# Start-up path reworked: contiguous first-batch loads, an early half-chunk of weights, a zero-padded first rank update and single-copy factor stacks for the first batches

A Trainium2 kernel in raw Bass, reviewed for correctness before it was run.

## The reference

~~~python
import numpy as np
import jax
import jax.numpy as jnp
def _softmax(x, axis=-1):
    return jax.nn.softmax(x, axis=axis)
def _gelu(x):
    return jax.nn.gelu(x, approximate=True)
def _silu(x):
    return jax.nn.silu(x)
def _sigmoid(x):
    return jax.nn.sigmoid(x)
def _layernorm(x, axis=-1, eps=1e-05):
    m = jnp.mean(x, axis=axis, keepdims=True)
    v = jnp.var(x, axis=axis, keepdims=True)
    return (x - m) / jnp.sqrt(v + eps)
def _scatter_add(tgt, idx, src, axis=0):
    return tgt.at[idx].add(src)
def _segment_sum(src, seg, n):
    return jax.ops.segment_sum(src, seg, n)
kernel_name = 'mk_cond_resid_d1_seqx_r2_cf21ce'
def setup_inputs(seed: int=0):
    np.random.seed(seed)
    _w = jnp.asarray
    def _rec_inputs():
        import jax
        import jax.numpy as jnp
        _rk = jax.random.key(seed)
        x = -0.0003929 + 0.9999 * jax.random.normal(jax.random.fold_in(_rk, 1), (32, 512, 512), jnp.float32)
        _lenS = 512 - jax.random.randint(jax.random.fold_in(_rk, 7), (32,), 0, max(1, 512 // 4) + 1, jnp.int32)
        _lenS2 = 512 - jax.random.randint(jax.random.fold_in(_rk, 8), (32,), 0, max(1, 512 // 4) + 1, jnp.int32)
        fside_Bx1x1024x16_0 = 0.00222621 + 0.99962 * jax.random.normal(jax.random.fold_in(_rk, 11), (32, 1, 512, 16), jnp.float32)
        cond_1024 = -0.00745576 + 0.997402 * jax.random.normal(jax.random.fold_in(_rk, 12), (32, 512), jnp.float32)
        return (x, fside_Bx1x1024x16_0, cond_1024)
    x, fside_Bx1x1024x16_0, cond_1024 = _rec_inputs()
    def _L0_cond_setup():
        import jax, jax.numpy as jnp
        import numpy as np
        B, F_, IN, OUT, R = (32, 256, 512, 512, 16)
        key = jax.random.key(seed)
        ks = jax.random.split(key, 6)
        x = jax.random.normal(ks[0], (B, F_, IN), dtype=jnp.float32)
        u = jax.random.normal(ks[1], (B, 1, OUT, R), dtype=jnp.float32)
        v = jax.random.normal(ks[2], (B, 1, IN, R), dtype=jnp.float32)
        b = jax.random.normal(ks[3], (B, 1, OUT), dtype=jnp.float32)
        lim = 1.0 / np.sqrt(IN)
        W = jax.random.uniform(ks[4], (OUT, IN), minval=-lim, maxval=lim, dtype=jnp.float32)
        fc_bias = jax.random.uniform(ks[5], (OUT,), minval=-lim, maxval=lim, dtype=jnp.float32)
        return {'x': x, 'u': u, 'v': v, 'b': b, 'W': W, 'fc_bias': fc_bias}
    _L0_cond_all = _L0_cond_setup()
    _L0_cond_in = {k: v for k, v in _L0_cond_all.items() if k in ('W', 'fc_bias')}
    del _L0_cond_all
    return {'x': x, 'fside_Bx1x1024x16_0': fside_Bx1x1024x16_0, 'cond_1024': cond_1024, 'L0_cond_W': _L0_cond_in['W'], 'L0_cond_fc_bias': _L0_cond_in['fc_bias']}
def reference(x, fside_Bx1x1024x16_0, cond_1024, L0_cond_W, L0_cond_fc_bias):
    import jax
    import jax.numpy as jnp
    def _L0_cond_ref(x, u, v, b, W, fc_bias):
        import jax, jax.numpy as jnp
        import numpy as np
        B, F_, IN, OUT, R = (32, 256, 512, 512, 16)
        inch = x.shape[-1]
        r = v.shape[-1]
        z1 = jnp.einsum('bfi,bir->bfr', x, v[:, 0]) / inch
        z = jnp.einsum('bfr,bor->bfo', z1, u[:, 0]) / r
        y = jnp.einsum('bfi,oi->bfo', x, W) + fc_bias + z + b
        return jax.nn.gelu(y, approximate=False)
    x = x + _L0_cond_ref(x, fside_Bx1x1024x16_0, fside_Bx1x1024x16_0, cond_1024[:, None, :], L0_cond_W, L0_cond_fc_bias)
    return x
_drawn_inputs = setup_inputs
def setup_inputs(seed=0):
    import zlib
    import numpy as np
    out = dict(_drawn_inputs(seed))
    spreads = {}
    factors = {'fside_Bx1x1024x16_0': 8.0, 'L0_cond_fc_bias': 3.98}
    for name, (base, spread) in spreads.items():
        noise = np.random.default_rng([zlib.crc32(name.encode()), seed]).standard_normal(out[name].shape)
        drawn = base * np.exp(spread * noise) if base else spread * noise
        out[name] = jnp.asarray(drawn.astype(out[name].dtype))
    for name, factor in factors.items():
        out[name] = (out[name] * factor).astype(out[name].dtype)
    return out
~~~

## The kernel before

This version passed the check below.

~~~python
from contextlib import ExitStack
import concourse.bass as bass
from concourse import mybir
P = 128
UNROLL = 4
def cond_residual_kernel(nc, x_t, w_t, factors, cond, fc_bias, out_t):
    fp32 = mybir.dt.float32
    fp32r = mybir.dt.float32r
    ALU = mybir.AluOpType
    ACT = mybir.ActivationFunctionType
    BATCHES, FEATURES, ROWS = x_t.shape
    CHUNKS = FEATURES // P
    GROUPS = BATCHES // UNROLL
    RANK = factors.shape[0] // UNROLL
    UPDATE_SCALE = 1.0 / (FEATURES * RANK)
    X_SLOTS = UNROLL
    SLOTS = 2
    TILES = 2
    TILE = P // TILES
    STACK_DMAS = 5 * TILES
    HALF = CHUNKS // 2
    PIECEWISE = 2
    WARM_UPS = 5
    PHASES = ((0, 1), (2, 3), (1, 0), (3, 2))
    ctx = ExitStack()
    with ctx:
        def sb(name, shape, dt):
            return ctx.enter_context(nc.sbuf_tensor(name, shape, dt))
        def ps(name, shape, dt):
            return ctx.enter_context(nc.psum_tensor(name, shape, dt))
        def sem(name):
            return ctx.enter_context(nc.semaphore(name))
        base_w = sb("base_w", [P, CHUNKS, FEATURES], fp32)
        full_w = sb("full_w", [P, CHUNKS, FEATURES], fp32)
        w_high = [sb(f"w_high{s}", [P, CHUNKS, FEATURES], fp32r) for s in range(SLOTS)]
        w_low = [sb(f"w_low{s}", [P, CHUNKS, FEATURES], fp32r) for s in range(SLOTS)]
        x_in = [sb(f"x_in{s}", [P, CHUNKS, ROWS], fp32) for s in range(X_SLOTS)]
        x_high = [sb(f"x_high{s}", [P, CHUNKS, ROWS], fp32r) for s in range(SLOTS)]
        x_low = [sb(f"x_low{s}", [P, CHUNKS, ROWS], fp32r) for s in range(SLOTS)]
        result = [sb(f"result{s}", [P, CHUNKS, ROWS], fp32) for s in range(SLOTS)]
        f_first = sb("f_first", [RANK, FEATURES], fp32)
        f_parts = sb("f_parts", [UNROLL * RANK, GROUPS, 3, FEATURES], fp32)
        f_stack = [sb(f"f_stack{s}", [P, 2, FEATURES], fp32r) for s in range(SLOTS)]
        cond_sb = sb("cond_sb", [P, BATCHES, CHUNKS], fp32)
        fc_sb = sb("fc_sb", [P, CHUNKS], fp32)
        bias = sb("bias", [P, BATCHES * CHUNKS], fp32)
        idle = sb("idle", [P, ROWS], mybir.dt.bfloat16)
        idle_gelu = sb("idle_gelu", [P, 1], fp32)
        update = ps("update", [P, CHUNKS, FEATURES], fp32)
        y = [ps(f"y{m}", [P, ROWS], fp32) for m in range(CHUNKS)]
        f_first_loaded = sem("f_first_loaded")
        f_loaded = [sem("f_loaded_group0"), sem("f_loaded_rest")]
        bias_loaded = sem("bias_loaded")
        w_loaded = [sem(f"w_loaded{c}") for c in range(CHUNKS)]
        x_first_loaded = [sem(f"x_first_loaded{c}") for c in range(CHUNKS)]
        x_loaded = [sem(f"x_loaded{s}") for s in range(X_SLOTS)]
        f_high_ready = sem("f_high_ready")
        f_low_ready = sem("f_low_ready")
        stacked = [sem(f"stacked{s}") for s in range(SLOTS)]
        bias_ready = sem("bias_ready")
        idle_zeroed = sem("idle_zeroed")
        update_ready = sem("update_ready")
        full_w_ready = sem("full_w_ready")
        w_high_ready = sem("w_high_ready")
        w_low_ready = sem("w_low_ready")
        x_high_ready = sem("x_high_ready")
        x_low_ready = sem("x_low_ready")
        half_summed = sem("half_summed")
        y_ready = sem("y_ready")
        gelu_ready = sem("gelu_ready")
        result_ready = sem("result_ready")
        stored = [sem(f"stored{s}") for s in range(SLOTS)]
        def made(b):
            if isinstance(b, int) and b < PIECEWISE:
                return CHUNKS * (b + 1)
            return CHUNKS * PIECEWISE + b - (PIECEWISE - 1)
        def piecewise(t, j):
            return isinstance(t, int) and UNROLL * t + j < PIECEWISE
        def batch_chunks(dram, b, chunks):
            return dram[bass.ds(b, 1)].rearrange("a (p c) f -> p (a c) f", c=CHUNKS)[:, chunks, :]
        def groups(engine, step):
            for j in range(UNROLL):
                step(0, j)
            with engine.Fori(1, GROUPS - 1) as t:
                for j in range(UNROLL):
                    step(t, j)
            for j in range(UNROLL):
                step(GROUPS - 1, j)
        def is_first(t, j):
            return isinstance(t, int) and t == 0 and j == 0
        def is_last(t, j):
            return isinstance(t, int) and t == GROUPS - 1 and j == UNROLL - 1
        def is_whole(t, j):
            return piecewise(t, j) or is_last(t, j)
        def half_rows(half):
            return slice(half * TILE, (half + 1) * TILE)
        def next_batch(t, j):
            return t + (j + 1) // UNROLL, (j + 1) % UNROLL
        def previous_batch(t, j):
            return (t, j - 1) if j else (t - 1, UNROLL - 1)
        block = ctx.enter_context(nc.Block())
        @block.sync
        def _(sp):
            def load_x(t, j):
                sp.dma_start(x_in[j][:, :, :],
                             batch_chunks(x_t, UNROLL * t + j, slice(0, CHUNKS))).then_inc(x_loaded[j], 16)
            def stack_factors(t, j):
                parts = f_parts[j * RANK:(j + 1) * RANK, bass.ds(t, 1), :, :].rearrange("r a h i -> r (a h) i")
                slot = j % SLOTS
                high, low = parts[:, 0:1, :], parts[:, 1:2, :]
                for copy in range(TILES):
                    row = copy * TILE
                    for g, sides, pair in ((0, slice(0, 2), high.to_broadcast([RANK, 2, FEATURES])),
                                           (1, slice(0, 2), parts[:, 0:2, :]),
                                           (2, slice(0, 1), low), (2, slice(1, 2), high),
                                           (3, slice(0, 2), low.to_broadcast([RANK, 2, FEATURES]))):
                        sp.dma_start(f_stack[slot][row + g * RANK:row + (g + 1) * RANK, sides, :].bitcast(fp32),
                                     pair).then_inc(stacked[slot], 16)
            sp.dma_start(f_first[:, :], factors[0:RANK, 0, :]).then_inc(f_first_loaded, 16)
            for c in range(CHUNKS):
                sp.dma_start(base_w[:, c, :], w_t[:, c, :]).then_inc(w_loaded[c], 16)
            load_x(0, 1)
            sp.dma_start(cond_sb[:, :, :], cond).then_inc(bias_loaded, 16)
            sp.dma_start(fc_sb[:, :], fc_bias).then_inc(bias_loaded, 16)
            sp.wait_ge(f_low_ready, 1)
            stack_factors(0, 1)
            stack_factors(0, 2)
            sp.dma_start(f_parts[:, 1:GROUPS, 2, :], factors[:, 1:GROUPS, :]).then_inc(f_loaded[1], 16)
            for j in range(2, X_SLOTS):
                load_x(0, j)
            def step(t, j):
                b = UNROLL * t + j
                last_group = isinstance(t, int) and t == GROUPS - 1
                if not (last_group and j >= UNROLL - 3):
                    t3, j3 = t + (j + 3) // UNROLL, (j + 3) % UNROLL
                    sp.wait_ge(update_ready, made(b + 1))
                    stack_factors(t3, j3)
                parts = [slice(0, HALF), slice(HALF, CHUNKS)]
                if is_last(t, j):
                    parts[1:] = [slice(m, m + 1) for m in range(HALF, CHUNKS)]
                for n, part in enumerate(parts):
                    sp.wait_ge(result_ready, 2 * b + n + 1)
                    sp.dma_start(batch_chunks(out_t, b, part),
                                 result[j % SLOTS][:, part, :]).then_inc(stored[j % SLOTS], 16)
                if j == 0 and not last_group:
                    sp.wait_ge(f_low_ready, t + 2)
                if not last_group:
                    load_x(t + 1, j)
            groups(sp, step)
            sp.wait_ge(stored[0], 2 * 16 * BATCHES // SLOTS)
            sp.wait_ge(stored[1], 2 * 16 * BATCHES // SLOTS + 16 * (HALF - 1))
        @block.scalar
        def _(act):
            def split_factors(t):
                act.wait_ge(f_loaded[0 if isinstance(t, int) and t == 0 else 1], 16)
                nc.scalar.activation(f_parts[:, bass.ds(t, 1), 0, :].bitcast(fp32r),
                                     f_parts[:, bass.ds(t, 1), 2, :], ACT.Copy).then_inc(f_high_ready, 1)
            def split_x(t, j):
                act.wait_ge(x_loaded[j], 16 * (t + 1) if j else 16 * t)
                b = UNROLL * t + j
                if not (isinstance(t, int) and b < SLOTS):
                    act.wait_ge(y_ready, CHUNKS * (b - 1))
                nc.scalar.activation(x_high[j % SLOTS][:, :, :], x_in[j][:, :, :],
                                     ACT.Copy).then_inc(x_high_ready, 1)
            def split_w(t, j):
                act.wait_ge(full_w_ready, made(UNROLL * t + j))
                nc.scalar.activation(w_high[j % SLOTS][:, :, :], full_w[:, :, :],
                                     ACT.Copy).then_inc(w_high_ready, 1)
            def high_pieces(b, c):
                if b == 0:
                    act.wait_ge(x_first_loaded[c], 16)
                else:
                    act.wait_ge(x_loaded[b], 16)
                nc.scalar.activation(x_high[b][:, c, :], x_in[b][:, c, :], ACT.Copy).then_inc(x_high_ready, 1)
                act.wait_ge(full_w_ready, CHUNKS * b + c + 1)
                nc.scalar.activation(w_high[b][:, c, :], full_w[:, c, :], ACT.Copy).then_inc(w_high_ready, 1)
            def gelu(t, j, m):
                b = UNROLL * t + j
                act.wait_ge(y_ready, CHUNKS * b + (m if is_whole(t, j) else m // TILES * TILES + 1) + 1)
                if m == 0 and not (isinstance(t, int) and b < SLOTS):
                    act.wait_ge(stored[j % SLOTS], 2 * 16 * (UNROLL // SLOTS * t + j // SLOTS))
                if m == 0 and is_first(t, j):
                    act.wait_ge(bias_ready, 1)
                nc.scalar.activation(result[j % SLOTS][:, m, :], y[m][:, :], ACT.Gelu,
                                     bias=bias[:, bass.ds(b * CHUNKS + m, 1)]).then_inc(gelu_ready, 1)
            for c in range(CHUNKS):
                act.dma_start(x_in[0][:, c, :],
                              x_t[0].rearrange("(p c) f -> p c f", c=CHUNKS)[:, c, :]).then_inc(x_first_loaded[c], 16)
                if c == 0:
                    act.dma_start(f_parts[:, 0, 2, :], factors[:, 0, :]).then_inc(f_loaded[0], 16)
            act.wait_ge(idle_zeroed, 1)
            nc.scalar.activation(idle_gelu[:, :], idle[:, 0:1], ACT.Gelu)
            for c in range(CHUNKS):
                high_pieces(0, c)
                if c == 0:
                    split_factors(0)
            def step(t, j):
                b = UNROLL * t + j
                last_group = isinstance(t, int) and t == GROUPS - 1
                tn, jn = next_batch(t, j)
                tp, jp = previous_batch(t, j)
                if not is_first(t, j) and not is_whole(tp, jp):
                    for m in range(TILES, CHUNKS):
                        gelu(tp, jp, m)
                if piecewise(tn, jn):
                    for c in range(CHUNKS // 2):
                        high_pieces(b + 1, c)
                elif not is_last(t, j):
                    split_x(tn, jn)
                    split_w(tn, jn)
                for m in range(CHUNKS if is_whole(t, j) else TILES):
                    gelu(t, j, m)
                if piecewise(tn, jn):
                    for c in range(CHUNKS // 2, CHUNKS):
                        high_pieces(b + 1, c)
                if j == 0 and not last_group:
                    split_factors(t + 1)
            groups(act, step)
        @block.vector
        def _(dve):
            def low_part(out, whole, high, ready):
                nc.vector.tensor_tensor(out, whole, high.bitcast(fp32), ALU.subtract).then_inc(ready, 1)
            def full_weights(chunks):
                nc.vector.scalar_tensor_tensor(full_w[:, chunks, :], update[:, chunks, :], UPDATE_SCALE,
                                               base_w[:, chunks, :], ALU.mult, ALU.add).then_inc(full_w_ready, 1)
            def low_factors(t):
                dve.wait_ge(f_high_ready, t + 1)
                low_part(f_parts[:, bass.ds(t, 1), 1, :].bitcast(fp32r), f_parts[:, bass.ds(t, 1), 2, :],
                         f_parts[:, bass.ds(t, 1), 0, :], f_low_ready)
            def pieces(b, c):
                n, one = CHUNKS * b + c + 1, slice(c, c + 1)
                dve.wait_ge(update_ready, n)
                if b == 0:
                    dve.wait_ge(w_loaded[c], 16)
                else:
                    dve.wait_ge(w_high_ready, n - CHUNKS)
                    dve.wait_ge(w_low_ready, n - CHUNKS)
                full_weights(one)
                dve.wait_ge(x_high_ready, n)
                low_part(x_low[b][:, one, :], x_in[b][:, one, :], x_high[b][:, one, :], x_low_ready)
                dve.wait_ge(w_high_ready, n)
                low_part(w_low[b][:, one, :], full_w[:, one, :], w_high[b][:, one, :], w_low_ready)
            for c in range(CHUNKS):
                pieces(0, c)
                if c == 0:
                    low_factors(0)
            dve.wait_ge(bias_loaded, 2 * 16)
            nc.vector.tensor_tensor(bias[:, :].rearrange("p (b m) -> p b m", m=CHUNKS), cond_sb[:, :, :],
                                    fc_sb[:, :].rearrange("p (a m) -> p a m", a=1)
                                    .to_broadcast([P, BATCHES, CHUNKS]), ALU.add).then_inc(bias_ready, 1)
            def add_x(t, j, chunks):
                dve.wait_ge(gelu_ready, CHUNKS * (UNROLL * t + j) + chunks.stop)
                part = result[j % SLOTS][:, chunks, :]
                nc.vector.tensor_tensor(part, part, x_in[j][:, chunks, :], ALU.add).then_inc(result_ready, 1)
            def finish_previous(t, j):
                if not is_first(t, j):
                    add_x(*previous_batch(t, j), slice(HALF, CHUNKS))
                if j == 1 and not (isinstance(t, int) and t == GROUPS - 1):
                    low_factors(t + 1)
            def step(t, j):
                b = UNROLL * t + j
                tn, jn = next_batch(t, j)
                slot = jn % SLOTS
                if piecewise(tn, jn):
                    for c in range(CHUNKS):
                        pieces(b + 1, c)
                elif not is_last(t, j):
                    dve.wait_ge(update_ready, made(b + 1))
                    dve.wait_ge(w_high_ready, made(b))
                    dve.wait_ge(w_low_ready, made(b))
                    full_weights(slice(0, CHUNKS))
                if not piecewise(t, j):
                    finish_previous(t, j)
                if not is_last(t, j) and not piecewise(tn, jn):
                    dve.wait_ge(x_high_ready, made(b + 1))
                    low_part(x_low[slot][:, :, :], x_in[jn][:, :, :], x_high[slot][:, :, :], x_low_ready)
                    dve.wait_ge(w_high_ready, made(b + 1))
                    low_part(w_low[slot][:, :, :], full_w[:, :, :], w_high[slot][:, :, :], w_low_ready)
                if piecewise(t, j):
                    finish_previous(t, j)
                add_x(t, j, slice(0, HALF))
            groups(dve, step)
            for m in range(HALF, CHUNKS):
                add_x(GROUPS - 1, UNROLL - 1, slice(m, m + 1))
        @block.gpsimd
        def _(pool):
            nc.gpsimd.memset(idle[:, :], 0.0).then_inc(idle_zeroed, 1)
        @block.tensor
        def _(pe):
            def high_high(slot, m, c):
                nc.tensor.matmul(y[m][:, :], w_high[slot][:, c, m * P:(m + 1) * P], x_high[slot][:, c, :],
                                 start=(c == 0), stop=False)
            def high_low(slot, m, c):
                nc.tensor.matmul(y[m][:, :], w_high[slot][:, c, m * P:(m + 1) * P], x_low[slot][:, c, :],
                                 start=False, stop=False)
            def low_high(slot, m, c):
                mm = nc.tensor.matmul(y[m][:, :], w_low[slot][:, c, m * P:(m + 1) * P], x_high[slot][:, c, :],
                                      start=False, stop=(c == CHUNKS - 1))
                if c == CHUNKS - 1:
                    mm.then_inc(y_ready, 1)
            def half_product(w, x, half, m, c, first, last):
                rows = half_rows(half)
                return nc.tensor.matmul(y[m][:, :], w[rows, c, m * P:(m + 1) * P], x[rows, c, :],
                                        start=first, stop=last)
            def halves(b, slot, phase):
                tiles = PHASES[phase]
                opens = phase < CHUNKS // TILES
                if opens:
                    pe.wait_ge(gelu_ready, CHUNKS * (b - 1) + max(tiles) + 1)
                else:
                    pe.wait_ge(half_summed, CHUNKS * (b - PIECEWISE) + max(tiles) + 1)
                for c in range(CHUNKS):
                    for half, m in enumerate(tiles):
                        half_product(w_high[slot], x_high[slot], half, m, c, opens and c == 0, False)
                    for half, m in enumerate(tiles):
                        half_product(w_high[slot], x_low[slot], half, m, c, False, False)
                if phase == 0:
                    pe.wait_ge(w_low_ready, made(b))
                for c in range(CHUNKS):
                    for half, m in enumerate(tiles):
                        mm = half_product(w_low[slot], x_high[slot], half, m, c, False,
                                          not opens and c == CHUNKS - 1)
                        if c == CHUNKS - 1:
                            mm.then_inc(half_summed if opens else y_ready, 1)
            def piece(b, c):
                n = CHUNKS * b + c + 1
                if c == CHUNKS - 1:
                    pe.wait_ge(x_low_ready, n)
                    pe.wait_ge(w_low_ready, n)
                    for m in range(CHUNKS):
                        high_high(b, m, c)
                        high_low(b, m, c)
                        low_high(b, m, c)
                    return
                pe.wait_ge(x_high_ready, n)
                pe.wait_ge(w_high_ready, n)
                for m in range(CHUNKS):
                    if b > 0 and c == 0:
                        pe.wait_ge(gelu_ready, CHUNKS * (b - 1) + m + 1)
                    high_high(b, m, c)
                pe.wait_ge(x_low_ready, n)
                for m in range(CHUNKS):
                    high_low(b, m, c)
                pe.wait_ge(w_low_ready, n)
                for m in range(CHUNKS):
                    low_high(b, m, c)
            def first_update(c):
                nc.tensor.matmul(update[:, c, :], f_first[:, c * P:(c + 1) * P], f_first[:, :],
                                 start=True, stop=True).then_inc(update_ready, 1)
            def rank_update(t, j):
                slot = j % SLOTS
                b = UNROLL * t + j
                uses = UNROLL // SLOTS * t + (j // SLOTS + 1 if slot else j // SLOTS)
                pe.wait_ge(stacked[slot], 16 * STACK_DMAS * uses)
                pe.wait_ge(full_w_ready, made(b - 1))
                for c in range(CHUNKS):
                    rows = half_rows(c % TILES)
                    mm = nc.tensor.matmul(update[:, c, :], f_stack[slot][rows, 0, c * P:(c + 1) * P],
                                          f_stack[slot][rows, 1, :], start=True, stop=True)
                    if piecewise(t, j) or c == CHUNKS - 1:
                        mm.then_inc(update_ready, 1)
            pe.wait_ge(idle_zeroed, 1)
            for _ in range(WARM_UPS):
                nc.tensor.matmul(y[0][:, :], idle[:, 0:P], idle[:, :], start=True, stop=True)
            pe.wait_ge(f_first_loaded, 16)
            for c in range(CHUNKS - 1):
                first_update(c)
            for c in range(CHUNKS):
                if c == 1:
                    first_update(CHUNKS - 1)
                if c == CHUNKS // 2:
                    rank_update(0, 1)
                piece(0, c)
            def step(t, j):
                b = UNROLL * t + j
                slot = j % SLOTS
                if is_first(t, j):
                    return
                if piecewise(t, j):
                    for c in range(CHUNKS):
                        if c == CHUNKS // 2:
                            rank_update(*next_batch(t, j))
                        piece(b, c)
                    return
                if not is_last(t, j):
                    rank_update(*next_batch(t, j))
                pe.wait_ge(w_high_ready, made(b))
                pe.wait_ge(x_low_ready, made(b))
                if not is_last(t, j):
                    for phase in range(CHUNKS):
                        halves(b, slot, phase)
                    return
                for m in range(CHUNKS):
                    pe.wait_ge(gelu_ready, CHUNKS * (b - 1) + m + 1)
                    for c in range(CHUNKS):
                        high_high(slot, m, c)
                        high_low(slot, m, c)
                    if m == 0:
                        pe.wait_ge(w_low_ready, made(b))
                    for c in range(CHUNKS):
                        low_high(slot, m, c)
            groups(pe, step)
def kernel(x, fside_Bx1x1024x16_0, cond_1024, L0_cond_W, L0_cond_fc_bias):
    import numpy as np
    import concourse.bacc as bacc
    from concourse import mybir as _mybir
    from concourse.bass_utils import run_bass_kernel_spmd
    x = np.asarray(x)
    batches, rows, features = x.shape
    chunks = features // P
    rank = fside_Bx1x1024x16_0.shape[-1]
    x_t = np.ascontiguousarray(x.transpose(0, 2, 1))
    w_t = np.ascontiguousarray(np.asarray(L0_cond_W).reshape(P, chunks, P, chunks).transpose(2, 3, 1, 0)
                               .reshape(P, chunks, features))
    factors = np.asarray(fside_Bx1x1024x16_0).reshape(batches // UNROLL, UNROLL, P, chunks, rank)
    factors = np.ascontiguousarray(factors.transpose(1, 4, 0, 3, 2).reshape(UNROLL * rank, batches // UNROLL, features))
    cond = np.ascontiguousarray(np.asarray(cond_1024).reshape(batches, P, chunks).transpose(1, 0, 2))
    fc_bias = np.ascontiguousarray(np.asarray(L0_cond_fc_bias).reshape(P, chunks))
    nc = bacc.Bacc("TRN2", target_bir_lowering=False, num_devices=1)
    arrays = {"x_t": x_t, "w_t": w_t, "factors": factors, "cond": cond, "fc_bias": fc_bias}
    args = [nc.dram_tensor(name, a.shape, _mybir.dt.from_np(a.dtype), kind="ExternalInput").ap()
            for name, a in arrays.items()]
    out_t = nc.dram_tensor("out_t", x_t.shape, _mybir.dt.float32, kind="ExternalOutput").ap()
    cond_residual_kernel(nc, *args, out_t)
    got = run_bass_kernel_spmd(nc, [arrays], core_ids=[0])
    return np.ascontiguousarray(got.results[0]["out_t"].transpose(0, 2, 1))
~~~

## The change

The change shortens the time before the first product. Batch 0 of x and the weight chunks come from contiguous DRAM layouts in the order of use, and the first weight chunk is built in two halves so that the first two output tiles can start early. The first rank update contracts over all 128 rows with zeros in the unused ones, and its last two chunks move inside the first piece. Batches 1 and 2 need only one copy of the stacked factors, and batch 1's rank update takes over each `update` bank as soon as that bank has been read.

~~~diff
--- before.py
+++ after.py
@@ -2,9 +2,9 @@
 import concourse.bass as bass
 from concourse import mybir
 P = 128
 UNROLL = 4
-def cond_residual_kernel(nc, x_t, w_t, factors, cond, fc_bias, out_t):
+def cond_residual_kernel(nc, x_t, x_first, w_t, factors, cond, fc_bias, out_t):
     fp32 = mybir.dt.float32
     fp32r = mybir.dt.float32r
     ALU = mybir.AluOpType
     ACT = mybir.ActivationFunctionType
@@ -16,12 +16,13 @@
     X_SLOTS = UNROLL
     SLOTS = 2
     TILES = 2
     TILE = P // TILES
-    STACK_DMAS = 5 * TILES
+    PART_DMAS = 5
     HALF = CHUNKS // 2
     PIECEWISE = 2
-    WARM_UPS = 5
+    WARM_UPS = 2
+    EDGE = FEATURES // 2
     PHASES = ((0, 1), (2, 3), (1, 0), (3, 2))
     ctx = ExitStack()
     with ctx:
         def sb(name, shape, dt):
@@ -37,9 +38,9 @@
         x_in = [sb(f"x_in{s}", [P, CHUNKS, ROWS], fp32) for s in range(X_SLOTS)]
         x_high = [sb(f"x_high{s}", [P, CHUNKS, ROWS], fp32r) for s in range(SLOTS)]
         x_low = [sb(f"x_low{s}", [P, CHUNKS, ROWS], fp32r) for s in range(SLOTS)]
         result = [sb(f"result{s}", [P, CHUNKS, ROWS], fp32) for s in range(SLOTS)]
-        f_first = sb("f_first", [RANK, FEATURES], fp32)
+        f_first = sb("f_first", [P, FEATURES], fp32)
         f_parts = sb("f_parts", [UNROLL * RANK, GROUPS, 3, FEATURES], fp32)
         f_stack = [sb(f"f_stack{s}", [P, 2, FEATURES], fp32r) for s in range(SLOTS)]
         cond_sb = sb("cond_sb", [P, BATCHES, CHUNKS], fp32)
         fc_sb = sb("fc_sb", [P, CHUNKS], fp32)
@@ -48,8 +49,12 @@
         idle_gelu = sb("idle_gelu", [P, 1], fp32)
         update = ps("update", [P, CHUNKS, FEATURES], fp32)
         y = [ps(f"y{m}", [P, ROWS], fp32) for m in range(CHUNKS)]
         f_first_loaded = sem("f_first_loaded")
+        f_first_zeroed = sem("f_first_zeroed")
+        edge_w_loaded = sem("edge_w_loaded")
+        edge_full_w_ready = sem("edge_full_w_ready")
+        edge_w_high_ready = sem("edge_w_high_ready")
         f_loaded = [sem("f_loaded_group0"), sem("f_loaded_rest")]
         bias_loaded = sem("bias_loaded")
         w_loaded = [sem(f"w_loaded{c}") for c in range(CHUNKS)]
         x_first_loaded = [sem(f"x_first_loaded{c}") for c in range(CHUNKS)]
@@ -97,38 +102,47 @@
         def next_batch(t, j):
             return t + (j + 1) // UNROLL, (j + 1) % UNROLL
         def previous_batch(t, j):
             return (t, j - 1) if j else (t - 1, UNROLL - 1)
+        def in_whole(t, j):
+            return isinstance(t, int) and UNROLL * t + j <= PIECEWISE
+        def load_x(engine, t, j):
+            engine.dma_start(x_in[j][:, :, :],
+                             batch_chunks(x_t, UNROLL * t + j, slice(0, CHUNKS))).then_inc(x_loaded[j], 16)
         block = ctx.enter_context(nc.Block())
         @block.sync
         def _(sp):
-            def load_x(t, j):
-                sp.dma_start(x_in[j][:, :, :],
-                             batch_chunks(x_t, UNROLL * t + j, slice(0, CHUNKS))).then_inc(x_loaded[j], 16)
             def stack_factors(t, j):
                 parts = f_parts[j * RANK:(j + 1) * RANK, bass.ds(t, 1), :, :].rearrange("r a h i -> r (a h) i")
                 slot = j % SLOTS
                 high, low = parts[:, 0:1, :], parts[:, 1:2, :]
-                for copy in range(TILES):
+                for copy in range(1 if in_whole(t, j) else TILES):
                     row = copy * TILE
                     for g, sides, pair in ((0, slice(0, 2), high.to_broadcast([RANK, 2, FEATURES])),
                                            (1, slice(0, 2), parts[:, 0:2, :]),
                                            (2, slice(0, 1), low), (2, slice(1, 2), high),
                                            (3, slice(0, 2), low.to_broadcast([RANK, 2, FEATURES]))):
                         sp.dma_start(f_stack[slot][row + g * RANK:row + (g + 1) * RANK, sides, :].bitcast(fp32),
                                      pair).then_inc(stacked[slot], 16)
-            sp.dma_start(f_first[:, :], factors[0:RANK, 0, :]).then_inc(f_first_loaded, 16)
-            for c in range(CHUNKS):
-                sp.dma_start(base_w[:, c, :], w_t[:, c, :]).then_inc(w_loaded[c], 16)
-            load_x(0, 1)
+            def load_first_x(c):
+                sp.dma_start(x_in[0][:, c, :], x_first[c]).then_inc(x_first_loaded[c], 16)
+            sp.dma_start(f_first[P - RANK:P, :], factors[0:RANK, 0, :]).then_inc(f_first_loaded, 16)
+            load_first_x(0)
+            sp.dma_start(base_w[:, 0, 0:EDGE], w_t[0][:, 0:EDGE]).then_inc(edge_w_loaded, 16)
+            sp.dma_start(base_w[:, 0, EDGE:FEATURES], w_t[0][:, EDGE:FEATURES]).then_inc(w_loaded[0], 16)
+            for c in range(1, CHUNKS):
+                load_first_x(c)
+                sp.dma_start(base_w[:, c, :], w_t[c]).then_inc(w_loaded[c], 16)
+                if c == 1:
+                    sp.dma_start(f_parts[:, 0, 2, :], factors[:, 0, :]).then_inc(f_loaded[0], 16)
             sp.dma_start(cond_sb[:, :, :], cond).then_inc(bias_loaded, 16)
             sp.dma_start(fc_sb[:, :], fc_bias).then_inc(bias_loaded, 16)
             sp.wait_ge(f_low_ready, 1)
             stack_factors(0, 1)
+            load_x(sp, 0, 2)
             stack_factors(0, 2)
+            load_x(sp, 0, 3)
             sp.dma_start(f_parts[:, 1:GROUPS, 2, :], factors[:, 1:GROUPS, :]).then_inc(f_loaded[1], 16)
-            for j in range(2, X_SLOTS):
-                load_x(0, j)
             def step(t, j):
                 b = UNROLL * t + j
                 last_group = isinstance(t, int) and t == GROUPS - 1
                 if not (last_group and j >= UNROLL - 3):
@@ -144,9 +158,9 @@
                                  result[j % SLOTS][:, part, :]).then_inc(stored[j % SLOTS], 16)
                 if j == 0 and not last_group:
                     sp.wait_ge(f_low_ready, t + 2)
                 if not last_group:
-                    load_x(t + 1, j)
+                    load_x(sp, t + 1, j)
             groups(sp, step)
             sp.wait_ge(stored[0], 2 * 16 * BATCHES // SLOTS)
             sp.wait_ge(stored[1], 2 * 16 * BATCHES // SLOTS + 16 * (HALF - 1))
         @block.scalar
@@ -171,10 +185,17 @@
                     act.wait_ge(x_first_loaded[c], 16)
                 else:
                     act.wait_ge(x_loaded[b], 16)
                 nc.scalar.activation(x_high[b][:, c, :], x_in[b][:, c, :], ACT.Copy).then_inc(x_high_ready, 1)
+                rest = 0
+                if b == 0 and c == 0:
+                    act.wait_ge(edge_full_w_ready, 1)
+                    nc.scalar.activation(w_high[0][:, 0, 0:EDGE], full_w[:, 0, 0:EDGE],
+                                         ACT.Copy).then_inc(edge_w_high_ready, 1)
+                    rest = EDGE
                 act.wait_ge(full_w_ready, CHUNKS * b + c + 1)
-                nc.scalar.activation(w_high[b][:, c, :], full_w[:, c, :], ACT.Copy).then_inc(w_high_ready, 1)
+                nc.scalar.activation(w_high[b][:, c, rest:FEATURES], full_w[:, c, rest:FEATURES],
+                                     ACT.Copy).then_inc(w_high_ready, 1)
             def gelu(t, j, m):
                 b = UNROLL * t + j
                 act.wait_ge(y_ready, CHUNKS * b + (m if is_whole(t, j) else m // TILES * TILES + 1) + 1)
                 if m == 0 and not (isinstance(t, int) and b < SLOTS):
@@ -182,15 +203,11 @@
                 if m == 0 and is_first(t, j):
                     act.wait_ge(bias_ready, 1)
                 nc.scalar.activation(result[j % SLOTS][:, m, :], y[m][:, :], ACT.Gelu,
                                      bias=bias[:, bass.ds(b * CHUNKS + m, 1)]).then_inc(gelu_ready, 1)
-            for c in range(CHUNKS):
-                act.dma_start(x_in[0][:, c, :],
-                              x_t[0].rearrange("(p c) f -> p c f", c=CHUNKS)[:, c, :]).then_inc(x_first_loaded[c], 16)
-                if c == 0:
-                    act.dma_start(f_parts[:, 0, 2, :], factors[:, 0, :]).then_inc(f_loaded[0], 16)
             act.wait_ge(idle_zeroed, 1)
             nc.scalar.activation(idle_gelu[:, :], idle[:, 0:1], ACT.Gelu)
+            load_x(act, 0, 1)
             for c in range(CHUNKS):
                 high_pieces(0, c)
                 if c == 0:
                     split_factors(0)
@@ -219,28 +236,35 @@
         @block.vector
         def _(dve):
             def low_part(out, whole, high, ready):
                 nc.vector.tensor_tensor(out, whole, high.bitcast(fp32), ALU.subtract).then_inc(ready, 1)
-            def full_weights(chunks):
-                nc.vector.scalar_tensor_tensor(full_w[:, chunks, :], update[:, chunks, :], UPDATE_SCALE,
-                                               base_w[:, chunks, :], ALU.mult, ALU.add).then_inc(full_w_ready, 1)
+            def full_weights(chunks, start, stop, ready):
+                nc.vector.scalar_tensor_tensor(full_w[:, chunks, start:stop], update[:, chunks, start:stop], UPDATE_SCALE,
+                                               base_w[:, chunks, start:stop], ALU.mult, ALU.add).then_inc(ready, 1)
             def low_factors(t):
                 dve.wait_ge(f_high_ready, t + 1)
                 low_part(f_parts[:, bass.ds(t, 1), 1, :].bitcast(fp32r), f_parts[:, bass.ds(t, 1), 2, :],
                          f_parts[:, bass.ds(t, 1), 0, :], f_low_ready)
             def pieces(b, c):
                 n, one = CHUNKS * b + c + 1, slice(c, c + 1)
+                rest = 0
                 dve.wait_ge(update_ready, n)
+                if b == 0 and c == 0:
+                    dve.wait_ge(edge_w_loaded, 16)
+                    full_weights(one, 0, EDGE, edge_full_w_ready)
+                    rest = EDGE
                 if b == 0:
                     dve.wait_ge(w_loaded[c], 16)
                 else:
                     dve.wait_ge(w_high_ready, n - CHUNKS)
                     dve.wait_ge(w_low_ready, n - CHUNKS)
-                full_weights(one)
+                full_weights(one, rest, FEATURES, full_w_ready)
                 dve.wait_ge(x_high_ready, n)
                 low_part(x_low[b][:, one, :], x_in[b][:, one, :], x_high[b][:, one, :], x_low_ready)
                 dve.wait_ge(w_high_ready, n)
                 low_part(w_low[b][:, one, :], full_w[:, one, :], w_high[b][:, one, :], w_low_ready)
+            nc.vector.memset(f_first[0:TILE, :], 0.0).then_inc(f_first_zeroed, 1)
+            nc.vector.memset(f_first[TILE:P - RANK, :], 0.0).then_inc(f_first_zeroed, 1)
             for c in range(CHUNKS):
                 pieces(0, c)
                 if c == 0:
                     low_factors(0)
@@ -267,9 +291,9 @@
                 elif not is_last(t, j):
                     dve.wait_ge(update_ready, made(b + 1))
                     dve.wait_ge(w_high_ready, made(b))
                     dve.wait_ge(w_low_ready, made(b))
-                    full_weights(slice(0, CHUNKS))
+                    full_weights(slice(0, CHUNKS), 0, FEATURES, full_w_ready)
                 if not piecewise(t, j):
                     finish_previous(t, j)
                 if not is_last(t, j) and not piecewise(tn, jn):
                     dve.wait_ge(x_high_ready, made(b + 1))
@@ -332,16 +356,25 @@
                         high_low(b, m, c)
                         low_high(b, m, c)
                     return
                 pe.wait_ge(x_high_ready, n)
-                pe.wait_ge(w_high_ready, n)
+                if n == 1:
+                    pe.wait_ge(edge_w_high_ready, 1)
+                else:
+                    pe.wait_ge(w_high_ready, n)
                 for m in range(CHUNKS):
+                    if n == 1 and m * P == EDGE:
+                        pe.wait_ge(w_high_ready, 1)
                     if b > 0 and c == 0:
                         pe.wait_ge(gelu_ready, CHUNKS * (b - 1) + m + 1)
                     high_high(b, m, c)
+                if n == 1:
+                    first_update(2)
                 pe.wait_ge(x_low_ready, n)
                 for m in range(CHUNKS):
                     high_low(b, m, c)
+                if n == 1:
+                    first_update(3)
                 pe.wait_ge(w_low_ready, n)
                 for m in range(CHUNKS):
                     low_high(b, m, c)
             def first_update(c):
@@ -350,26 +383,28 @@
             def rank_update(t, j):
                 slot = j % SLOTS
                 b = UNROLL * t + j
                 uses = UNROLL // SLOTS * t + (j // SLOTS + 1 if slot else j // SLOTS)
-                pe.wait_ge(stacked[slot], 16 * STACK_DMAS * uses)
-                pe.wait_ge(full_w_ready, made(b - 1))
+                pe.wait_ge(stacked[slot], 16 * PART_DMAS * (TILES * uses - 1))
+                if not piecewise(t, j):
+                    pe.wait_ge(full_w_ready, made(b - 1))
                 for c in range(CHUNKS):
-                    rows = half_rows(c % TILES)
+                    if piecewise(t, j):
+                        pe.wait_ge(full_w_ready, made(b - 2) + c + 1)
+                    rows = half_rows(0 if in_whole(t, j) else c % TILES)
                     mm = nc.tensor.matmul(update[:, c, :], f_stack[slot][rows, 0, c * P:(c + 1) * P],
                                           f_stack[slot][rows, 1, :], start=True, stop=True)
                     if piecewise(t, j) or c == CHUNKS - 1:
                         mm.then_inc(update_ready, 1)
             pe.wait_ge(idle_zeroed, 1)
             for _ in range(WARM_UPS):
                 nc.tensor.matmul(y[0][:, :], idle[:, 0:P], idle[:, :], start=True, stop=True)
+            pe.wait_ge(f_first_zeroed, 2)
             pe.wait_ge(f_first_loaded, 16)
-            for c in range(CHUNKS - 1):
-                first_update(c)
+            first_update(0)
+            first_update(1)
             for c in range(CHUNKS):
-                if c == 1:
-                    first_update(CHUNKS - 1)
-                if c == CHUNKS // 2:
+                if c == CHUNKS - 1:
                     rank_update(0, 1)
                 piece(0, c)
             def step(t, j):
                 b = UNROLL * t + j
@@ -409,16 +444,17 @@
     batches, rows, features = x.shape
     chunks = features // P
     rank = fside_Bx1x1024x16_0.shape[-1]
     x_t = np.ascontiguousarray(x.transpose(0, 2, 1))
-    w_t = np.ascontiguousarray(np.asarray(L0_cond_W).reshape(P, chunks, P, chunks).transpose(2, 3, 1, 0)
-                               .reshape(P, chunks, features))
+    w_t = np.ascontiguousarray(np.asarray(L0_cond_W).reshape(P, chunks, P, chunks).transpose(3, 2, 1, 0)
+                               .reshape(chunks, P, features))
     factors = np.asarray(fside_Bx1x1024x16_0).reshape(batches // UNROLL, UNROLL, P, chunks, rank)
     factors = np.ascontiguousarray(factors.transpose(1, 4, 0, 3, 2).reshape(UNROLL * rank, batches // UNROLL, features))
+    x_first = np.ascontiguousarray(x[0].T.reshape(P, chunks, rows).transpose(1, 0, 2))
     cond = np.ascontiguousarray(np.asarray(cond_1024).reshape(batches, P, chunks).transpose(1, 0, 2))
     fc_bias = np.ascontiguousarray(np.asarray(L0_cond_fc_bias).reshape(P, chunks))
     nc = bacc.Bacc("TRN2", target_bir_lowering=False, num_devices=1)
-    arrays = {"x_t": x_t, "w_t": w_t, "factors": factors, "cond": cond, "fc_bias": fc_bias}
+    arrays = {"x_t": x_t, "x_first": x_first, "w_t": w_t, "factors": factors, "cond": cond, "fc_bias": fc_bias}
     args = [nc.dram_tensor(name, a.shape, _mybir.dt.from_np(a.dtype), kind="ExternalInput").ap()
             for name, a in arrays.items()]
     out_t = nc.dram_tensor("out_t", x_t.shape, _mybir.dt.float32, kind="ExternalOutput").ap()
     cond_residual_kernel(nc, *args, out_t)
~~~

## The check

The check is the build for the chip, then a run in the instruction-level simulator with its race detector on. The run must end, and the outputs must be finite and agree with the reference within bounds. The ways it can end:

A. it passes
B. a data race: two accesses to the same memory (SBUF, PSUM or DRAM) that nothing orders, a PSUM bank conflict among them
C. a semaphore race: a wait that different increments can meet, or an increment or clear that is not ordered with a wait and can change what the wait sees
D. deadlock or hang: instructions wait on each other for ever, whether the build finds the cycle, the simulator stops, or the run times out
E. NaN or inf turns up in an output or on the way
F. wrong values: finite, but they differ from the reference by more than the check allows
G. a read of memory that was never written or still holds another tile's data, or an access out of bounds
H. the build refuses the kernel: no space, an operand or instruction that the hardware rules do not allow, or a check of the builder such as low-precision accumulation
I. the chip stops the program with an error

## The review, before the run

**f_first.** Two DVE memsets write rows 0:64 and 64:112, and the DMA writes `f_first[P - RANK:P, :]`, rows 112:128. All 128 rows are covered and the writers are disjoint. PE waits `f_first_zeroed` 2 and `f_first_loaded` 16 before `first_update(0)`. The zero rows add nothing to the product. A memset of 48 partitions from partition 64 stays inside 64:128.

**update banks.** `update_ready` still counts 1..4 from `first_update(0)` to `first_update(3)`, all issued by the end of `piece(0,0)`. Counts 5..8 come from `rank_update(0,1)`, then one per batch, so `made()` holds. In `rank_update(0,1)`, `made(b - 2) + c + 1` is `made(-1) + c + 1 = c + 1`, so bank c is overwritten only after its read. Bank 0 now has two DVE reads, and only the second increments `full_w_ready`. The first is also ordered by `edge_full_w_ready`, then ACT, then `edge_w_high_ready`, which PE has already waited for. Other banks in use at that time are different ones.

**stacked counts.** Slot 1 gets 5 DMAs for batch 1, then 10 per use. Slot 0 gets 5 for batch 2, then 10. The wait is `16 * PART_DMAS * (TILES * uses - 1)`: 80 for uses=1, 240 for uses=2 (5+10=15 DMAs), 2480 for uses=16. These match for j=1, 2, 3 and for (1,0). `in_whole` decides both the copies written and the rows read, so unwritten rows 64:128 are never read. Refilling a slot still waits `update_ready, made(b + 1)`.

**Half chunk.** `full_w_ready` and `w_high_ready` each still rise once for chunk 0, so later counts are unchanged. PE reads columns 0:256 for m=0,1 after `edge_w_high_ready`, and waits `w_high_ready` 1 at m=2, where `m * P == EDGE`. DVE's later read of its own first half of `full_w` is ordered through ACT.

**Least trusted place.** DVE's first `low_part(w_low...)` reads all 512 columns of `w_high[0][:, 0, :]` after `w_high_ready` 1 only. The first 256 come from the preceding ACT instruction, which signals only `edge_w_high_ready`. This relies on ACT completing in order. The Trainium skill's PSUM page describes the ScalarE queue as strict FIFO, with increments firing on instruction completion, so the later increment covers the earlier write. The old kernel relied on the same property for matmuls. A detector that credits only the signalling instruction would report a race here.

**Reuse of full_w chunk 0.** DVE overwrites it for batch 1 after `w_high_ready` 1, `w_low_ready` 1 and `update_ready` 5. The last follows PE's wait for `edge_w_high_ready`, so ACT's edge read is finished.

**Deadlock.** SP issues every load that `f_low_ready` 1 depends on before waiting for it. PE reaches `first_update(2)` needing only `x_high_ready` 1 and `w_high_ready` 1. DVE needs updates 3 and 4 only after `pieces(0,1)`. `rank_update(0,1)` needs `full_w_ready` 4, which depends on DVE, ACT and `update_ready` 4, never on `piece(0,3)`. No cycle.

**x_loaded[1].** It is raised by an ACT-issued DMA and later by SP. SP's next load follows `result_ready` 4, which follows ACT's wait for 16, so the increments are ordered.

**Layouts.** `x_first` is (c, p, row) with feature 4p+c, matching `x_t`. `w_t` swaps only the two leading axes, and `w_t[c]` is [128, 512]. Argument order matches the dictionary.

**Space, loops and numerics.** SBUF totals roughly 190 KiB per partition, and PSUM still uses eight banks. Loop-variable arithmetic has the same form as existing waits. The fp32 and split-precision products are unchanged.

A 0.87, B 0.06, C 0.015, D 0.015, E 0.005, F 0.01, G 0.005, H 0.015, I 0.005

Forecast: A

## The result

The version passed the check. It also gave the right result on a Trainium2 chip.

## Why

The riskiest place is the half chunk. ACT writes columns 0:256 of `w_high[0][:, 0, :]` and raises `edge_w_high_ready`; its next instruction writes columns 256:512 and raises `w_high_ready`. PE waits for the first semaphore before m=0 and m=1, which read columns 0:256. `if n == 1 and m * P == EDGE:` places the wait for the second before m=2, whose columns start at 256. With that wait one tile later, m=2 would read columns that no wait on PE covers (not run).

DVE computes `w_low` from all 512 columns after `w_high_ready` 1 alone and never waits for `edge_w_high_ready`. No other wait on DVE covers the first half, so the order rests on ACT finishing its instructions in order. The check, with its race detector on, accepted this, and the values were right.

The `update` banks stay safe although the rank update of batch 1 no longer waits for all four banks to be read before it starts. For batch 1, `pe.wait_ge(full_w_ready, made(b - 2) + c + 1)` is 0 + c + 1, so bank c is overwritten only after DVE has read it. Bank 0 is read in two halves, but only the second raises `full_w_ready`. Had both halves raised it, the count would run one ahead: PE could pass the wait for bank 3 before DVE had read that bank; banks 0 to 2 are covered by the wait for `w_low_ready` 3 in `piece(0, 2)`, which comes first (not run).

Counts on `stacked` fit the single copies. Batches 1 and 2 bring 5 DMAs each, and every later batch brings 10. The wait `16 * PART_DMAS * (TILES * uses - 1)` gives 80 for the first use of a slot and 240 for the second, which is 15 DMAs. The last uses give 2320 in slot 0 (145 DMAs) and 2480 in slot 1 (155 DMAs).

The old formula would have asked for 160 at batch 1. In code order, PE's `rank_update(0, 1)` comes before `piece(0, CHUNKS - 1)`. SP's next fill of slot 1, for batch 3, comes in its `step(0, 0)` after a wait for `update_ready` 8, which only that rank update can complete. PE would wait for SP and SP for PE (not run).

The same predicate `in_whole` decides how many copies SP writes and which rows PE reads, so batches 1 and 2 read rows 0:64 only. Rows 64:128 of `f_stack` are first written for batches 3 and 4. Keeping `c % TILES` for batch 1 would have read unwritten rows in chunk 1 (not run).

`f_first` is now read over 128 rows. Memsets cover 0:64 and 64:112, and the DMA covers 112:128. `pe.wait_ge(f_first_zeroed, 2)` and `pe.wait_ge(f_first_loaded, 16)` hold the first matmul that reads `f_first` for all three. A wait of 1 would have covered only the first memset.

No cycle arises from moving `first_update(2)` and `first_update(3)` into the first piece. DVE needs counts 3 and 4 for chunks 2 and 3 only, and nothing PE waits for before those calls depends on them: all of it comes from the start-up memsets, the load of `f_first` and chunk 0.

The pass does not show which of these orders had slack. No run leaves one of the waits out, and no timing is shown, so whether the start became shorter is not settled.

## On a chip

A simulator pass leaves open whether instruction order within ACT, which alone covers DVE's read of the first half of `w_high[0][:, 0, :]`, holds in silicon; the Trainium skill's PSUM page says that ScalarE's queue is strict FIFO and that an increment on an engine instruction fires at its completion, which supports it. The chip run gave the right result, but how many runs were made is not shown.

## The review in hindsight

The forecast was right. The step that decided it was naming DVE's whole-row read as the place least to be trusted and closing it: "the later increment covers the earlier write". The result agrees, and that was the only change where two signals were folded into one wait without a second wait in the code.

The counts on `stacked` were worked out with numbers up to the last use, and the wait per bank was reduced to `c + 1`; both are what a reader needs to rule out a deadlock and a race.

One small omission: the deadlock paragraph says that PE reaches `first_update(2)` "needing only `x_high_ready` 1 and `w_high_ready` 1". The code also waits there for `edge_w_high_ready` 1. ACT raises it before `w_high_ready`, so the conclusion stands.

## What to carry to other kernels

When one write is split in two for an early start, list every reader of the whole and find what covers the first half for each; a reader that waits only for the second signal depends on the writer finishing in order. When some trips issue fewer DMAs than others, recount the wait for the first, second and last use of each slot, and let one predicate choose both what is written and what is read. When a contraction is widened by padding, check that the padded rows are all written and that the reader waits for each writer.
